# A change to a kernel

A Trainium2 kernel in Tile for eight cores. Each change is traced through the code before it is run; then its result is given, and at the end why.

## The inputs

From the reference program:

~~~python
kernel_name = 'mk_hybrid_d1_jaxref_r8_c76305'
~~~

The reference program's inputs, by name, type and shape, before any split over the cores:

~~~text
L0_attn_a_x: bfloat16 [4, 1024, 128]
L0_attn_a_Wq: bfloat16 [128, 128]
L0_attn_a_bq: bfloat16 [128]
L0_attn_a_Wk: bfloat16 [128, 128]
L0_attn_a_bk: bfloat16 [128]
L0_attn_a_Wv: bfloat16 [128, 128]
L0_attn_a_bv: bfloat16 [128]
L0_attn_a_Wo: bfloat16 [128, 128]
L0_attn_a_bo: bfloat16 [128]
L0_attn_a_layerscale: bfloat16 [128]
L0_attn_b_Wq: bfloat16 [128, 1024]
L0_attn_b_Wk: bfloat16 [128, 1024]
L0_attn_b_Wv: bfloat16 [128, 1024]
L0_attn_b_Wo: bfloat16 [1024, 128]
L0_ffn_ln_g: bfloat16 [128]
L0_ffn_ln_b: bfloat16 [128]
L0_ffn_router_w: bfloat16 [128, 8]
L0_ffn_eg: bfloat16 [8, 128]
L0_ffn_eb: bfloat16 [8, 128]
L0_ffn_W1: bfloat16 [8, 128, 512]
L0_ffn_b1: bfloat16 [8, 512]
L0_ffn_W2: bfloat16 [8, 128, 512]
L0_ffn_b2: bfloat16 [8, 512]
L0_ffn_Wo: bfloat16 [8, 512, 128]
L0_ffn_bo: bfloat16 [8, 128]
~~~

## The kernel

This version passes the check below.

~~~python
import math
import concourse.bass as bass
import concourse.tile as tile
import concourse.dve_ops as dops
from concourse import mybir
F32 = mybir.dt.float32
BF = mybir.dt.bfloat16
FP16 = mybir.dt.float16
ALU = mybir.AluOpType
ACT = mybir.ActivationFunctionType
AX = mybir.AxisListType
PSUM = bass.MemoryType.PSUM
EPS = 1e-5
def input_shard_spec():
    return {"L0_attn_a_x": (("core_a", "core_b"), None, None)}
class K:
    pass
def rsqrt(nc, c, out, var, n):
    nc.vector.tensor_scalar(out, var, EPS, None, ALU.add)
    nc.gpsimd.tensor_tensor(out, out, c.nhalf[:, 0:n], ALU.pow)
def stats(nc, pool, src, n, tag):
    st = pool.tile([128, n, 6], F32, name=f"st_{tag}", tag=f"st_{tag}")
    mv = pool.tile([128, n, 2], F32, name=f"mv_{tag}", tag=f"mv_{tag}")
    for i in range(n):
        nc.vector.bn_stats(st[:, i, :], src(i))
    for i in range(n):
        nc.vector.bn_aggr(mv[:, i, :], st[:, i, :])
    return mv
def ln_stats(nc, c, pool, src, n, tag):
    mv = stats(nc, pool, src, n, tag)
    rs = pool.tile([128, n], F32, name=f"rs_{tag}", tag=f"rs_{tag}")
    rsqrt(nc, c, rs[:], mv[:, :, 1], n)
    return mv, rs
def eye(nc, t, n=128):
    nc.gpsimd.memset(t, 0.0)
    nc.gpsimd.affine_select(out=t, in_=t, compare_op=ALU.not_equal, fill=1.0,
                            base=0, pattern=[[-1, n]], channel_multiplier=1)
def consts(nc, c, pool):
    c.idh = pool.tile([128, 128], FP16, name="idh")
    eye(nc, c.idh[:])
    c.cen = pool.tile([128, 128], FP16, name="cen")
    nc.vector.tensor_scalar(c.cen[:], c.idh[:], 1.0 / 128, None, ALU.subtract)
    c.nhalf = pool.tile([128, 16], F32, name="nhalf")
    nc.vector.memset(c.nhalf[:], -0.5)
    c.one = pool.tile([128, 16], F32, name="one")
    nc.vector.memset(c.one[:], 1.0)
    c.onesb = pool.tile([128, 128], BF, name="onesb")
    nc.vector.memset(c.onesb[:], 1.0)
def consts2(nc, c, pool):
    c.idb = pool.tile([128, 128], BF, name="idb")
    nc.gpsimd.tensor_copy(c.idb[:], c.idh[:])
    c.id32 = pool.tile([128, 128], F32, name="id32")
    nc.gpsimd.tensor_copy(c.id32[:], c.idh[:])
    c.ind = pool.tile([128, 16], BF, name="ind")
    nc.gpsimd.memset(c.ind[:], 1.0)
    nc.gpsimd.affine_select(out=c.ind[:], in_=c.ind[:], compare_op=ALU.is_ge, fill=0.0,
                            base=7, pattern=[[8, 16]], channel_multiplier=-1)
    c.m0 = pool.tile([128, 8, 16], F32, name="m0")
    nc.gpsimd.memset(c.m0[:], 1.0)
    nc.gpsimd.memset(c.m0[:, :, 0:1], 0.0)
    c.rr, c.d1 = [], []
    for k in range(2):
        c.rr.append(pool.tile([128, 8, 16], F32, name=f"rr{k}"))
        c.d1.append(pool.tile([128, 8, 16], F32, name=f"d1{k}"))
        nc.gpsimd.memset(c.rr[k][:], 0.0)
        nc.gpsimd.memset(c.d1[k][:], 0.0)
    c.sel = pool.tile([128, 8, 128], BF, name="sel")
    nc.gpsimd.tensor_copy(c.sel[:].rearrange("p g (j r) -> p (g j) r", r=8), c.idb[:, :, None].to_broadcast([128, 128, 8]))
def attn_a(tc, nc, c, ins, par, g):
    P = "L0_attn_a_"
    x = ins[P + "x"]
    with tc.tile_pool(name="aa", bufs=1) as p, tc.tile_pool(name="aaps", bufs=1, space=PSUM) as pp:
        xb = p.tile([128, 8, 128], BF, name="xb")
        W4 = p.tile([128, 4, 128], BF, name="W4")
        nc.sync.dma_start(out=xb[:, 0:4, :], in_=x[0, bass.ds(par * 512, 512), :].rearrange("(p i) d -> p i d", i=4))
        for j, n in enumerate(("Wq", "Wk", "Wv", "Wo")):
            nc.scalar.dma_start(out=W4[:, j, :], in_=ins[P + n][:, :])
        nc.sync.dma_start(out=xb[:, 4:8, :], in_=x[0, bass.ds((1 - par) * 512, 512), :].rearrange("(p i) d -> p i d", i=4))
        bcol = p.tile([128, 5], BF, name="bcol")
        for j, n in enumerate(("bq", "bk", "bv", "bo", "layerscale")):
            nc.sync.dma_start(out=bcol[:, j:j + 1], in_=ins[P + n][:, None])
        c.load_rest()
        sg = p.tile([128, 1], F32, name="sg")
        nc.scalar.activation(sg[:], c.one[:, 0:1], ACT.Sqrt)
        epst = p.tile([128, 1], F32, name="epst")
        nc.vector.memset(epst[:], EPS)
        nlog = p.tile([128, 1], F32, name="nlog")
        nc.vector.memset(nlog[:], -math.log(1024.0))
        ws = p.tile([128, 3], F32, name="ws")
        nc.vector.tensor_reduce(ws[:], W4[:, 0:3, :], AX.X, ALU.add)
        cv = p.tile([128, 3], F32, name="cv")
        nc.vector.tensor_sub(cv[:], bcol[:, 0:3], ws[:])
        nc.vector.tensor_scalar(cv[:], cv[:], 1.0 / 128, None, ALU.mult)
        b32 = p.tile([128, 2], F32, name="b32")
        nc.vector.tensor_copy(b32[:], bcol[:, 3:5])
        Wc = p.tile([128, 4, 128], FP16, name="Wc")
        for j in range(3):
            nc.vector.tensor_scalar(Wc[:, j, :], W4[:, j, :], cv[:, j:j + 1], None, ALU.add)
        nc.gpsimd.tensor_scalar(Wc[:, 3, :], W4[:, 3, :], b32[:, 1:2], None, ALU.mult)
        wps = pp.tile([128, 4, 128], F32, name="wps", tag="t2")
        for j in range(4):
            nc.tensor.matmul(wps[:, j, :], Wc[:, j, :], c.cen[:] if j < 2 else c.idh[:], start=True, stop=True)
        WT = p.tile([128, 4, 128], FP16, name="WT")
        nc.scalar.copy(WT[:], wps[:])
        st = p.tile([128, 8, 6], F32, name="st")
        mv = p.tile([128, 8, 2], F32, name="mv")
        rs = p.tile([128, 8], F32, name="rs")
        xn = p.tile([128, 8, 128], FP16, name="xn")
        xnT = p.tile([128, 8, 128], FP16, name="xnT")
        for h in range(2):
            for i in range(4 * h, 4 * h + 4):
                nc.vector.bn_stats(st[:, i, :], xb[:, i, :])
            for i in range(4 * h, 4 * h + 4):
                nc.vector.bn_aggr(mv[:, i, :], st[:, i, :])
            r = rs[:, 4 * h:4 * h + 4]
            nc.scalar.activation(r, mv[:, 4 * h:4 * h + 4, 1], ACT.Sqrt, bias=epst[:])
            nc.vector.reciprocal(r, r)
            for i in range(4 * h, 4 * h + 4):
                nc.vector.tensor_scalar(xn[:, i, :], xb[:, i, :], mv[:, i, 0:1], rs[:, i:i + 1], ALU.subtract, ALU.mult)
            tp = pp.tile([128, 4, 128], FP16, name="tp", tag=("t", "w2")[h])
            for i in range(4):
                nc.tensor.transpose(tp[:, i, :], xn[:, 4 * h + i, :], c.idh[:])
            nc.scalar.activation(xnT[:, 4 * h:4 * h + 4, :], tp[:], ACT.Identity, bias=c.one[:, 0:1])
        nc.scalar.activation(sg[:], rs[:, 4:5], ACT.Sigmoid)
        consts2(nc, c, g)
        dbo = p.tile([128, 128], FP16, name="dbo")
        nc.gpsimd.tensor_scalar(dbo[:], c.idh[:], b32[:, 0:1], b32[:, 1:2], ALU.mult, ALU.mult)
        qk = p.tile([128, 3, 512], FP16, name="qk")
        sq = p.tile([128, 3, 512], BF, name="sq")
        qps = pp.tile([128, 4, 128], F32, name="qps", tag="w", bufs=2)
        for i in range(4):
            nc.tensor.matmul(qps[:, i, :], xnT[:, i, :], WT[:, 0, :], start=True, stop=True)
        qt = p.tile([128, 4, 128], FP16, name="qt")
        nc.scalar.copy(qt[:], qps[:])
        qmv, qv = ln_stats(nc, c, p, lambda i: qps[:, i, :], 4, "q")
        qdg = p.tile([128, 4, 128], FP16, name="qdg")
        for i in range(4):
            nc.vector.tensor_scalar(qdg[:, i, :], c.idh[:], qv[:, i:i + 1], None, ALU.mult)
        v = p.tile([128, 8, 128], BF, name="v")
        kv = pp.tile([128, 8], F32, name="kv", tag="w3")
        rks = [p.tile([128, 4], F32, name=f"rk{h}") for h in range(2)]
        for h in range(2):
            kps = pp.tile([128, 512], F32, name="kps", tag="w", bufs=2)
            nc.tensor.matmul(kps[:], WT[:, 1, :], xnT[:, 4 * h:4 * h + 4, :], start=True, stop=True)
            nc.scalar.activation(sq[:, 1 + h, :], kps[:], ACT.Square)
            nc.vector.tensor_copy(qk[:, 1 + h, :], kps[:])
            for i in range(4):
                nc.tensor.matmul(kv[:, 4 * h + i:4 * h + i + 1], sq[:, 1 + h, i * 128:(i + 1) * 128], c.onesb[:, 0:1], start=True, stop=True)
            r = rks[h][:]
            nc.vector.tensor_scalar(r, kv[:, 4 * h:4 * h + 4], 128.0 * EPS, None, ALU.add)
            nc.gpsimd.tensor_tensor(r, r, c.nhalf[:, 0:4], ALU.pow)
        qT = pp.tile([128, 4, 128], F32, name="qT", tag="w2")
        for i in range(4):
            nc.tensor.matmul(qT[:, i, :], qt[:, i, :], qdg[:, i, :], start=True, stop=True)
        nc.vector.tensor_copy(qk[:, 0, :].rearrange("p (a b) -> p a b", a=4), qT[:])
        for h in range(2):
            vp = pp.tile([128, 4, 128], F32, name="vp", tag="t2")
            for i in range(4):
                nc.tensor.matmul(vp[:, i, :], xnT[:, 4 * h + i, :], WT[:, 2, :], start=True, stop=True)
            nc.scalar.copy(v[:, 4 * h:4 * h + 4, :], vp[:])
        at = p.tile([128, 8, 512], BF, name="at")
        oT = pp.tile([128, 512], F32, name="oT", tag="w2")
        bps = pp.tile([128, 128], F32, name="bps", tag="w3")
        nc.tensor.matmul(bps[:], c.onesb[:], dbo[:], start=True, stop=True)
        nc.vector.tensor_tensor(c.x1[:], xb[:, 0:4, :], bps[:, None, :].to_broadcast([128, 4, 128]), ALU.add)
        for k in range(8):
            s = pp.tile([128, 512], F32, name="s", tag="w", bufs=2)
            nc.tensor.matmul(s[:], qk[:, 1 + k // 4, (k % 4) * 128:(k % 4) * 128 + 128], qk[:, 0, :], start=True, stop=True)
            nc.scalar.activation(at[:, k, :], s[:], ACT.Sigmoid, bias=nlog[:], scale=rks[k // 4][:, k % 4:k % 4 + 1])
            nc.tensor.matmul(oT[:], v[:, k, :], at[:, k, :], start=(k == 0), stop=(k == 7))
        oTs = p.tile([128, 4, 128], BF, name="oTs")
        nc.vector.tensor_copy(oTs[:].rearrange("p a b -> p (a b)"), oT[:])
        pr = pp.tile([128, 4, 128], F32, name="pr", tag="t2")
        for i in range(4):
            nc.tensor.matmul(pr[:, i, :], oTs[:, i, :], WT[:, 3, :], start=True, stop=True)
        nc.vector.tensor_add(c.x1[:], c.x1[:], pr[:])
def ffn_dma(nc, c, ins, p, praw):
    P = "L0_ffn_"
    c.W1 = praw.tile([128, 8, 512], BF, name="W1")
    c.W2 = praw.tile([128, 8, 512], BF, name="W2")
    c.Wo = p.tile([128, 8, 4, 128], BF, name="Wo")
    c.e16 = p.tile([16, 128], BF, name="e16")
    nc.sync.dma_start(out=c.e16[0:8, :], in_=ins[P + "eg"][:, :])
    nc.sync.dma_start(out=c.e16[8:16, :], in_=ins[P + "eb"][:, :])
    c.b12 = p.tile([128, 2, 512], BF, name="b12")
    nc.vector.memset(c.b12[:], 0.0)
    nc.sync.dma_start(out=c.b12[0:8, 0, :], in_=ins[P + "b1"][:, :])
    nc.sync.dma_start(out=c.b12[0:8, 1, :], in_=ins[P + "b2"][:, :])
    for h in range(4):
        for t, n in ((c.W2, "W2"), (c.W1, "W1")):
            nc.sync.dma_start(out=t[:, 2 * h:2 * h + 2, :], in_=ins[P + n][2 * h:2 * h + 2].rearrange("e d h -> d e h"))
        if h == 0:
            c.rwb = p.tile([128, 8], BF, name="rwb")
            nc.sync.dma_start(out=c.rwb[:], in_=ins[P + "router_w"][:, :])
            c.gb = p.tile([1, 256], BF, name="gb")
            nc.sync.dma_start(out=c.gb[:, 0:128], in_=ins[P + "ln_g"][None, :])
            nc.sync.dma_start(out=c.gb[:, 128:256], in_=ins[P + "ln_b"][None, :])
    c.bo = p.tile([128, 128], BF, name="bo")
    nc.vector.memset(c.bo[:], 0.0)
    nc.sync.dma_start(out=c.bo[0:8, :], in_=ins[P + "bo"][:, :])
    for h in range(4):
        nc.sync.dma_start(out=c.Wo[:, 2 * h:2 * h + 2], in_=ins[P + "Wo"][2 * h:2 * h + 2].rearrange("e (p c) d -> p e c d", c=4))
def ffn_prep(nc, c, p, pp):
    c.rw = p.tile([128, 8], F32, name="rw")
    nc.gpsimd.tensor_copy(c.rw[:], c.rwb[:])
    c.lngb = p.tile([128, 2, 128], F32, name="lngb")
    gp = pp.tile([128, 256], F32, name="g", tag="h", bufs=6)
    nc.tensor.matmul(gp[:], c.onesb[0:1, :], c.gb[:], start=True, stop=True)
    nc.scalar.copy(c.lngb[:].rearrange("p a b -> p (a b)"), gp[:])
    t = pp.tile([128, 16], BF, name="tpe", tag="h", bufs=6)
    nc.tensor.transpose(t[:], c.e16[:], c.idb[0:16, 0:16])
    c.eT = p.tile([128, 16], F32, name="eT")
    nc.scalar.copy(c.eT[:], t[:])
    c.dT = p.tile([128, 8], F32, name="dT")
    nc.gpsimd.tensor_sub(c.dT[:], c.eT[:, 8:16], c.eT[:, 0:8])
    nc.gpsimd.tensor_scalar(c.dT[:], c.dT[:], 1.0 / 128, None, ALU.mult)
    c.b12s = p.tile([128, 2, 512], BF, name="b12s")
    nc.vector.tensor_scalar(c.b12s[:], c.b12[:], 1.0 / 128, None, ALU.mult)
    c.Wf = p.tile([128, 8, 2, 512], FP16, name="Wf")
def fold_weights(nc, c, p, pp):
    A = p.tile([128, 8, 128], FP16, name="A")
    for e in range(8):
        nc.gpsimd.tensor_scalar(A[:, e, :], c.idh[:], c.eT[:, e:e + 1], c.dT[:, e:e + 1], ALU.mult, ALU.add)
    for e in range(8):
        for j, W in ((1, c.W2), (0, c.W1)):
            w = pp.tile([128, 512], F32, name="wf", tag="h", bufs=6)
            nc.tensor.matmul(w[:], A[:, e, :], W[:, e, :], start=True, stop=False)
            nc.tensor.matmul(w[:], c.idb[:, e:e + 1].to_broadcast([128, 128]), c.b12s[:, j, :], start=False, stop=True)
            nc.scalar.copy(c.Wf[:, e, j, :], w[:])
def ffn(tc, nc, c, xin, xout, n, g):
    with tc.tile_pool(name=f"ff{n}", bufs=1) as p, tc.tile_pool(name=f"ffp{n}", bufs=1, space=PSUM) as pp:
        if n == 0:
            ffn_prep(nc, c, g, pp)
        mv = stats(nc, p, lambda i: xin[:, i, :], 4, "f0")
        r2 = p.tile([128, 4], F32, name="r2")
        nc.vector.tensor_scalar(r2[:], mv[:, :, 1], 1.0 + EPS, EPS * EPS, ALU.mult, ALU.add)
        nc.gpsimd.tensor_tensor(r2[:], r2[:], c.nhalf[:, 0:4], ALU.pow)
        xf = p.tile([128, 4, 128], F32, name="xf")
        for i in range(4):
            nc.vector.tensor_scalar(xf[:, i, :], xin[:, i, :], mv[:, i, 0:1], r2[:, i:i + 1], ALU.subtract, ALU.mult)
        nc.vector.tensor_mul(xf[:], xf[:], c.lngb[:, 0:1, :].to_broadcast([128, 4, 128]))
        nc.vector.tensor_add(xf[:], xf[:], c.lngb[:, 1:2, :].to_broadcast([128, 4, 128]))
        mv3, rs3 = ln_stats(nc, c, p, lambda i: xf[:, i, :], 4, "f3")
        xh = p.tile([128, 4, 128], FP16, name="xh")
        for i in range(4):
            nc.vector.tensor_scalar(xh[:, i, :], xf[:, i, :], mv3[:, i, 0:1], rs3[:, i:i + 1], ALU.subtract, ALU.mult)
        tp2 = pp.tile([128, 4, 128], FP16, name="tp2", tag="acc")
        for i in range(4):
            nc.tensor.transpose(tp2[:, i, :], xh[:, i, :], c.idh[:])
        xT = p.tile([128, 512], FP16, name="xT")
        nc.scalar.activation(xT[:].rearrange("p (a b) -> p a b", a=4), tp2[:], ACT.Identity, bias=c.one[:, 0:1])
        tp = pp.tile([128, 4, 128], F32, name="tp", tag="y")
        for i in range(4):
            nc.tensor.transpose(tp[:, i, :], xf[:, i, :], c.id32[:])
        xfT = p.tile([128, 4, 128], F32, name="xfT")
        nc.scalar.copy(xfT[:], tp[:])
        lgp = pp.tile([128, 4, 8], F32, name="lgp", tag="y")
        for i in range(4):
            nc.tensor.matmul(lgp[:, i, :], xfT[:, i, :], c.rw[:], start=True, stop=True)
        lg = p.tile([128, 4, 8], F32, name="lg")
        nc.vector.tensor_copy(lg[:], lgp[:])
        top = p.tile([128, 4, 8], F32, name="top")
        for i in range(4):
            nc.vector.max(top[:, i, :], lg[:, i, :])
        th = p.tile([128, 4], F32, name="th")
        g2 = p.tile([128, 4], F32, name="g2")
        nc.vector.tensor_sub(g2[:], top[:, :, 0], top[:, :, 1])
        nc.scalar.activation(th[:], g2[:], ACT.Tanh, scale=0.5)
        nc.vector.tensor_scalar(g2[:], th[:], -0.5, 0.5, ALU.mult, ALU.add)
        gate = p.tile([128, 4, 8], F32, name="gate")
        m1 = p.tile([128, 4, 8], F32, name="m1")
        bc = lambda t: t.to_broadcast([128, 4, 8])
        nc.vector.tensor_tensor(gate[:], lg[:], bc(top[:, :, 1:2]), ALU.is_ge)
        nc.vector.tensor_tensor(m1[:], lg[:], bc(top[:, :, 0:1]), ALU.is_ge)
        nc.vector.tensor_tensor(gate[:], gate[:], bc(g2[:, :, None]), ALU.mult)
        nc.vector.tensor_tensor(m1[:], m1[:], bc(th[:, :, None]), ALU.mult)
        nc.vector.tensor_add(gate[:], gate[:], m1[:])
        dg = p.tile([128, 8, 4, 128], FP16, name="dg")
        for e in range(8):
            nc.gpsimd.tensor_tensor(dg[:, e], c.idh[:, None, :].to_broadcast([128, 4, 128]),
                                    gate[:, :, e:e + 1].to_broadcast([128, 4, 128]), ALU.mult)
        if n == 0:
            fold_weights(nc, c, p, pp)
        acc = pp.tile([128, 4, 128], F32, name="acc", tag="acc")
        def second(e, hd):
            y = pp.tile([128, 4, 128], F32, name="y", tag="y")
            nc.tensor.matmul(y[:], c.idb[:, e:e + 1].to_broadcast([128, 128]), c.bo[:, None, :].to_broadcast([128, 4, 128]), start=True, stop=False, skip_group_check=True)
            for i in range(4):
                for k in range(4):
                    nc.tensor.matmul(y[:, i, :], hd[:, k, i * 128:(i + 1) * 128], c.Wo[:, e, k, :], start=False, stop=(k == 3), skip_group_check=True)
            yc = p.tile([128, 4, 128], FP16, name="yc", tag="yc", bufs=2)
            nc.vector.tensor_scalar(yc[:], y[:], 10000.0, -10000.0, ALU.min, ALU.max)
            return yc
        def gated(e, yc):
            for i in range(4):
                nc.tensor.matmul(acc[:, i, :], dg[:, e, i, :], yc[:, i, :], start=(e == 0 and i == 0), stop=(e == 7), skip_group_check=True)
        def layer1(st, j):
            e, kk = st // 2, st % 2
            ts = []
            for k in range(2):
                t = pp.tile([128, 512], F32, name=f"h{j}", tag="h", bufs=6)
                nc.tensor.matmul(t[:], c.Wf[:, e, j, :].rearrange("p (q k) -> p k q", k=4)[:, 2 * kk + k, :], xT[:], start=True, stop=True)
                ts.append(t)
            return ts
        def clipped(h2):
            cr = p.tile([128, 2, 512], FP16, name="cr", tag="cr", bufs=2)
            for k in range(2):
                nc.scalar.copy(cr[:, k, :], h2[k][:])
            cl = p.tile([128, 2, 512], FP16, name="cl", tag="cl", bufs=3)
            nc.vector.tensor_scalar(cl[:], cr[:], 20.0, -20.0, ALU.min, ALU.max)
            return cl
        cl = clipped(layer1(0, 1))
        hd, phd, yc = None, None, None
        for st in range(16):
            e, kk = st // 2, st % 2
            if kk == 0:
                phd, hd = hd, p.tile([128, 4, 512], FP16, name="hd", tag="hd", bufs=3)
            sl = p.tile([128, 2, 512], FP16, name="sl", tag="sl", bufs=3)
            nc.scalar.activation(sl[:], cl[:], ACT.Silu)
            if st < 15:
                cl = clipped(layer1(st + 1, 1))
            h1 = layer1(st, 0)
            for k in range(2):
                nc.vector.custom_op(dops.TENSOR_MUL_SAT, out=hd[:, 2 * kk + k, :], in0=h1[k][:], in1=sl[:, k, :], s0=10000.0, s1=-10000.0)
            if phd is not None:
                if kk == 0:
                    yc = second(e - 1, phd)
                else:
                    gated(e - 1, yc)
        prev = hd
        gated(7, second(7, prev))
        nc.vector.tensor_add(xout[:], xin[:], acc[:])
def weights_of(nc, c, pw, Mv, rL, rr, d1, tmp):
    nc.vector.tensor_tensor(rr[:, :, 0:15], Mv[:, :, 0:15], rL[:, :, 0:15], ALU.mult)
    nc.vector.tensor_copy(d1[:, :, 15], rL[:, :, 15])
    nc.vector.tensor_tensor_scan(tmp[:, ::-1], rr[:].rearrange("p a b -> p (a b)")[:, ::-1],
                                 d1[:].rearrange("p a b -> p (a b)")[:, ::-1], 0.0, ALU.mult, ALU.add)
def flash(tc, nc, c, p, KT, QT, V, oT, stat):
    ET = mybir.EngineType
    ND = {7: (6, 6)}
    with tc.tile_pool(name="abw", bufs=1) as pw, tc.tile_pool(name="abp1", bufs=1, space=PSUM) as pp, \
            tc.manual_schedule(engines={ET.PE, ET.Activation, ET.DVE, ET.Pool}):
        st = {}
        def S(i, t):
            if i >= 8:
                return
            if t == 0:
                st[i] = K()
                st[i].E = pw.tile([128, 2, 8, 512], BF, name="E", tag="E", bufs=3)
            s = pp.tile([128, 2, 512], F32, name="s", tag="s", bufs=2)
            for h in range(2):
                nc.tensor.matmul(s[:, h, :], KT[64 * h:64 * h + 64, i, t * 128:(t + 1) * 128],
                                 QT[64 * h:64 * h + 64, i, :], start=True, stop=True)
            st[i].s = getattr(st[i], "s", {})
            st[i].s[t] = s
        def ex(i, t):
            nc.scalar.activation(st[i].E[:, :, t, :], st[i].s[t][:], ACT.Exp, scale=0.125)
        def Lsum(i, t):
            k = st[i]
            if t == 0:
                k.L = pp.tile([128, 8, 16], F32, name="L", tag="L")
            for h in range(2):
                for q in range(4):
                    nc.tensor.matmul(k.L[:, 4 * h + q, :], k.E[:, h, t, q * 128:(q + 1) * 128], c.ind[:],
                                     start=(t == 0 and h == 0 and q == 0), stop=(t == 7), skip_group_check=True)
        def mx(i, t):
            k = st[i]
            if t == 1:
                k.m = pw.tile([128, 2, 512], BF, name="m", tag="m", bufs=2)
                nc.vector.tensor_tensor(k.m[:], k.E[:, :, 0, :], k.E[:, :, 1, :], ALU.max)
            elif t > 1:
                nc.vector.tensor_tensor(k.m[:], k.m[:], k.E[:, :, t, :], ALU.max)
        def lnL(k):
            k.lL = pw.tile([128, 8, 16], F32, name="lL", tag="lL", bufs=2)
            nc.scalar.activation(k.lL[:], k.L[:], ACT.Ln)
        def recL(k):
            k.rL = pw.tile([128, 8, 16], F32, name="rL", tag="rL", bufs=2)
            nc.scalar.activation(k.rL[:], k.lL[:], ACT.Exp, scale=-1.0)
        def tpm(k):
            k.tp = pp.tile([128, 8, 128], BF, name="tpm", tag="x")
            for g in range(8):
                nc.tensor.transpose(k.tp[:, g, :], k.m[:, g // 4, (g % 4) * 128:(g % 4) * 128 + 128], c.idb[:])
        def runmax(i, k):
            bm = pw.tile([128, 128], F32, name="bm", tag="bm", bufs=2)
            nc.vector.tensor_reduce(bm[:], k.tp[:].rearrange("q g (j r) -> q (g j) r", r=8), AX.X, ALU.max)
            k.M = pw.tile([128, 8, 16], F32, name="M", tag="M", bufs=2)
            nc.vector.tensor_tensor_scan(k.M[:].rearrange("p a b -> p (a b)"), c.m0[:].rearrange("p a b -> p (a b)"), bm[:], 0.0, ALU.mult, ALU.max)
            nc.gpsimd.tensor_copy(stat[:, i, :, 0], k.M[:, :, 0])
            nc.gpsimd.tensor_copy(stat[:, i, :, 1], k.M[:, :, 15])
        def wts(i, k):
            k.w = pw.tile([128, 128], BF, name="w", tag="w", bufs=2)
            weights_of(nc, c, pw, k.M, k.rL, c.rr[i % 2], c.d1[i % 2], k.w)
        def wtr(k):
            k.wtp = pp.tile([128, 128], BF, name="wtp", tag="x")
            nc.tensor.transpose(k.wtp[:], k.w[:], c.idb[:])
        def wTc(k):
            k.wT = pw.tile([128, 128], BF, name="wT", tag="wT", bufs=2)
            nc.scalar.copy(k.wT[:], k.wtp[:])
        def expand(k, h):
            wp = pp.tile([128, 4, 128], F32, name="wp", tag="x")
            for q in range(4):
                nc.tensor.matmul(wp[:, q, :], c.sel[:, 4 * h + q, :], k.wT[:], start=True, stop=True)
            k.wp = wp
        def wcopy(k, h):
            k.wsb = getattr(k, "wsb", {})
            k.wsb[h] = pw.tile([128, 512], BF, name="wsb", tag="wsb", bufs=4)
            nc.scalar.copy(k.wsb[h][:], k.wp[:].rearrange("p a b -> p (a b)"))
        def mulD(i, k, h):
            n = ND.get(i, (5, 4))[h]
            if h == 0:
                k.PD = pw.tile([128, 2, 6, 512], FP16, name="PD", tag="PD", bufs=2)
            nc.vector.tensor_tensor(k.PD[:, h, 0:n], k.E[:, h, 0:n], k.wsb[h][:, None, :].to_broadcast([128, n, 512]), ALU.mult)
        def mulP(i, k, h, t):
            n = ND.get(i, (5, 4))[h]
            k.PP = getattr(k, "PP", {})
            if t < n:
                return
            k.PP[h, t] = pw.tile([128, 512], FP16, name="PP", tag="PP", bufs=10)
            nc.gpsimd.tensor_tensor(k.PP[h, t][:], k.E[:, h, t], k.wsb[h][:], ALU.mult)
        def PV(i, t):
            k = st[i]
            if t == 0:
                k.o = pp.tile([128, 512], F32, name="ops", tag="o", bufs=2)
            for h in range(2):
                r = k.PP[h, t][:] if (h, t) in k.PP else k.PD[:, h, t]
                nc.tensor.matmul(k.o[64 * h:64 * h + 64, :], V[:, t, (2 * i + h) * 64:(2 * i + h + 1) * 64], r, start=(t == 0), stop=(t == 7))
        S(0, 0)
        for i in range(11):
            for t in range(8):
                if t < 7:
                    S(i, t + 1)
                else:
                    S(i + 1, 0)
                if i < 8:
                    ex(i, t)
                a, b, d = st.get(i - 1), st.get(i - 2), st.get(i - 3)
                if a is not None and t == 0:
                    Lsum(i - 1, 7)
                    mx(i - 1, 7)
                if i < 8:
                    if t == 2:
                        Lsum(i, 0)
                    if t >= 2:
                        Lsum(i, t - 1)
                    if t >= 1:
                        mx(i, t - 1)
                if a is not None:
                    if t == 0:
                        tpm(a)
                        lnL(a)
                    if t == 1:
                        recL(a)
                        runmax(i - 1, a)
                    if t == 2:
                        wts(i - 1, a)
                    if t == 4:
                        wtr(a)
                        wTc(a)
                    if t == 5:
                        expand(a, 0)
                        wcopy(a, 0)
                    if t == 6:
                        mulD(i - 1, a, 0)
                        mulP(i - 1, a, 0, 5)
                        expand(a, 1)
                        wcopy(a, 1)
                    if t == 7:
                        mulD(i - 1, a, 1)
                        mulP(i - 1, a, 1, 4)
                        mulP(i - 1, a, 1, 5)
                        mulP(i - 1, a, 0, 6)
                        mulP(i - 1, a, 1, 6)
                        mulP(i - 1, a, 0, 7)
                        mulP(i - 1, a, 1, 7)
                if b is not None and t >= 1:
                    PV(i - 2, t - 1)
                if d is not None and t == 0:
                    PV(i - 3, 7)
                    nc.scalar.copy(oT[:, i - 3, :], d.o[:])
def flash_shifted(tc, nc, c, p, KT, QT, V, oT):
    with tc.tile_pool(name="abw2", bufs=1) as pw, tc.tile_pool(name="abp3", bufs=1, space=PSUM) as pp:
        for i in range(8):
            def scores(t, last):
                s = pp.tile([128, 2, 512], F32, name="s2", tag="s")
                for h in range(2):
                    nc.tensor.matmul(s[:, h, :], KT[64 * h:64 * h + 64, i, t * 128:(t + 1) * 128],
                                     QT[64 * h:64 * h + 64, i, :], start=True, stop=last, skip_group_check=True)
                return s
            mx = pw.tile([128, 2, 512], F32, name="mx2", tag="mx")
            for t in range(8):
                s = scores(t, True)
                if t == 0:
                    nc.vector.tensor_copy(mx[:], s[:])
                else:
                    nc.vector.tensor_tensor(mx[:], mx[:], s[:], ALU.max)
            mq = pw.tile([128, 8], F32, name="mq", tag="mq")
            for g in range(8):
                tp = pp.tile([128, 128], F32, name="tpf", tag="x")
                nc.tensor.transpose(tp[:], mx[:, g // 4, (g % 4) * 128:(g % 4) * 128 + 128], c.id32[:])
                nc.vector.tensor_reduce(mq[:, g:g + 1], tp[:], AX.X, ALU.max)
            mb = pw.tile([128, 8], BF, name="mb", tag="mb")
            nc.vector.tensor_scalar(mb[:], mq[:], -1.0, None, ALU.mult)
            mt = pp.tile([8, 128], BF, name="mt", tag="x")
            nc.tensor.transpose(mt[:], mb[:], c.idb[:])
            mT = pw.tile([8, 128], BF, name="mT", tag="mT")
            nc.vector.tensor_copy(mT[:], mt[:])
            E = pw.tile([128, 2, 8, 512], BF, name="E2", tag="E")
            for t in range(8):
                s = scores(t, False)
                for g in range(8):
                    nc.tensor.matmul(s[:, g // 4, (g % 4) * 128:(g % 4) * 128 + 128], c.idb[0:8, g:g + 1].to_broadcast([8, 128]), mT[:],
                                     start=False, stop=True, skip_group_check=True)
                nc.scalar.activation(E[:, :, t, :], s[:], ACT.Exp, scale=0.125)
            L = pp.tile([128, 8, 16], F32, name="L2", tag="L")
            for h in range(2):
                for q in range(4):
                    for t in range(8):
                        nc.tensor.matmul(L[:, 4 * h + q, :], E[:, h, t, q * 128:(q + 1) * 128], c.ind[:], start=(t == 0), stop=(t == 7))
            m = pw.tile([128, 2, 512], BF, name="m2", tag="m")
            nc.vector.tensor_tensor(m[:], E[:, :, 0, :], E[:, :, 1, :], ALU.max)
            for t in range(2, 8):
                nc.vector.tensor_tensor(m[:], m[:], E[:, :, t, :], ALU.max)
            tp = pp.tile([128, 8, 128], BF, name="tpm2", tag="x")
            for g in range(8):
                nc.tensor.transpose(tp[:, g, :], m[:, g // 4, (g % 4) * 128:(g % 4) * 128 + 128], c.idb[:])
            bm = pw.tile([128, 128], F32, name="bm2", tag="bm")
            nc.vector.tensor_reduce(bm[:], tp[:].rearrange("q g (j r) -> q (g j) r", r=8), AX.X, ALU.max)
            M = pw.tile([128, 8, 16], F32, name="M2", tag="M")
            nc.vector.tensor_tensor_scan(M[:].rearrange("p a b -> p (a b)"), c.m0[:].rearrange("p a b -> p (a b)"), bm[:], 0.0, ALU.mult, ALU.max)
            rL = pw.tile([128, 8, 16], F32, name="rL2", tag="rL")
            nc.vector.tensor_scalar(rL[:], L[:], 1e-30, None, ALU.max)
            nc.vector.reciprocal(rL[:], rL[:])
            w = pw.tile([128, 128], BF, name="w2", tag="w")
            weights_of(nc, c, pw, M, rL, c.rr[0], c.d1[0], w)
            wtp = pp.tile([128, 128], BF, name="wtp2", tag="x")
            nc.tensor.transpose(wtp[:], w[:], c.idb[:])
            wT = pw.tile([128, 128], BF, name="wT2", tag="wT")
            nc.vector.tensor_copy(wT[:], wtp[:])
            o = pp.tile([128, 512], F32, name="o2", tag="o")
            Pm = pw.tile([128, 2, 8, 512], FP16, name="Pm2", tag="Pm")
            for h in range(2):
                wp = pp.tile([128, 4, 128], F32, name="wp2", tag="x")
                for q in range(4):
                    nc.tensor.matmul(wp[:, q, :], c.sel[:, 4 * h + q, :], wT[:], start=True, stop=True)
                wsb = pw.tile([128, 512], BF, name="wsb2", tag="wsb")
                nc.vector.tensor_copy(wsb[:], wp[:].rearrange("p a b -> p (a b)"))
                nc.vector.tensor_tensor(Pm[:, h], E[:, h], wsb[:, None, :].to_broadcast([128, 8, 512]), ALU.mult)
                for t in range(8):
                    nc.tensor.matmul(o[64 * h:64 * h + 64, :], V[:, t, (2 * i + h) * 64:(2 * i + h + 1) * 64], Pm[:, h, t, :], start=(t == 0), stop=(t == 7))
            nc.vector.tensor_copy(oT[:, i, :], o[:])
def attn_b(tc, nc, c, ins, xin, xout):
    P = "L0_attn_b_"
    with tc.tile_pool(name="ab", bufs=1) as p:
        Wq = c.Wqkv[:, 0]
        Wk = c.Wqkv[:, 1]
        Wv = c.Wqkv[:, 2]
        KT = p.tile([128, 8, 1024], FP16, name="KT")
        QT = p.tile([128, 8, 512], FP16, name="QT")
        V = p.tile([128, 8, 1024], FP16, name="V")
        with tc.tile_pool(name="ab0", bufs=1) as p0, tc.tile_pool(name="abp0", bufs=1, space=PSUM) as pp:
            gath = p0.tile([128, 8, 512], FP16, name="gath")
            xT = p0.tile([128, 512], FP16, name="xTb")
            xo = p0.tile([128, 2, 512], FP16, name="xo")
            mv, rs = ln_stats(nc, c, p, lambda i: xin[:, i, :], 4, "b0")
            xh = p0.tile([128, 4, 128], FP16, name="xhb")
            for i in range(4):
                nc.vector.tensor_scalar(xh[:, i, :], xin[:, i, :], mv[:, i, 0:1], rs[:, i:i + 1], ALU.subtract, ALU.mult)
            tp = pp.tile([128, 4, 128], FP16, name="tpx", tag="t")
            for i in range(4):
                nc.tensor.transpose(tp[:, i, :], xh[:, i, :], c.idh[:])
            qx = p0.tile([128, 512], FP16, name="qx")
            nc.scalar.copy(qx[:].rearrange("p (a b) -> p a b", a=4), tp[:])
            for i in range(4):
                nc.vector.tensor_copy(xT[:].rearrange("d (i m j r) -> d i j m r", i=4, m=2, j=8)[:, i],
                                      tp[:, i, :].rearrange("d (j m r) -> d j m r", j=8, m=2))
            with tc.collective(replica_groups=[list(range(8))], shared_outs=[gath[:]], sems=1) as cc:
                (recv,) = cc.sems
                inc = cc.remote_dma_broadcast_einops(gath[:], xT[:], remote_sem=recv, repeat="R p f -> S p R f")
                cc.wait_inc(recv, inc, acquire=[gath[:]])
            nc.sync.dma_start(out=xo[:], in_=gath[:, bass.ds(c.bat * 2, 2), :])
            xp = p0.tile([128, 8, 128], FP16, name="xp")
            for hb in range(2):
                nc.vector.tensor_copy(xp[:, :, hb * 64:(hb + 1) * 64], xo[:, hb, :].rearrange("d (t s) -> d t s", t=8))
            ev = [0]
            def evac(out, in_):
                ev[0] += 1
                (nc.scalar.copy if ev[0] % 2 else nc.vector.tensor_copy)(out, in_)
            for h2 in range(4):
                ps = pp.tile([128, 2, 512], F32, name="qp", tag="qp", bufs=3)
                for k in range(2):
                    hp = 2 * h2 + k
                    nc.tensor.matmul(ps[:, k, :], Wq[:, hp * 128:(hp + 1) * 128], qx[:], start=True, stop=True)
                evac(QT[:, 2 * h2:2 * h2 + 2, :], ps[:])
            for hp in range(8):
                ps = pp.tile([128, 2, 512], F32, name="kp", tag="qp", bufs=3)
                for hb in range(2):
                    nc.tensor.matmul(ps[:, hb, :], Wk[:, hp * 128:(hp + 1) * 128], xp[:, 4 * hb:4 * hb + 4, :], start=True, stop=True)
                evac(KT[:, hp, :].rearrange("p (a b) -> p a b", a=2), ps[:])
            for t in range(8):
                ps = pp.tile([128, 2, 512], F32, name="vp", tag="qp", bufs=3)
                for hb in range(2):
                    nc.tensor.matmul(ps[:, hb, :], xp[:, t, :], Wv[:, hb * 512:(hb + 1) * 512], start=True, stop=True)
                evac(V[:, t, :].rearrange("p (a b) -> p a b", a=2), ps[:])
        oT = p.tile([128, 8, 512], FP16, name="oT")
        stat = p.tile([128, 8, 8, 2], F32, name="stat")
        flag = p.tile([1, 1], mybir.dt.int32, name="flag")
        flash(tc, nc, c, p, KT, QT, V, oT, stat)
        with tc.tile_pool(name="abf", bufs=1, space=PSUM) as pp:
            ok = p.tile([128, 2], F32, name="ok")
            nc.vector.tensor_reduce(ok[:, 0:1], stat[:, :, :, 0].rearrange("p a b -> p (a b)"), AX.X, ALU.min)
            nc.vector.tensor_reduce(ok[:, 1:2], stat[:, :, :, 1].rearrange("p a b -> p (a b)"), AX.X, ALU.max)
            okb = p.tile([128, 2], BF, name="okb")
            nc.vector.tensor_scalar(okb[:, 0:1], ok[:, 0:1], 1e-20, None, ALU.is_ge)
            nc.vector.tensor_scalar(okb[:, 1:2], ok[:, 1:2], 1e20, None, ALU.is_le)
            fp = pp.tile([1, 2], F32, name="fp")
            nc.tensor.matmul(fp[:], c.onesb[:, 0:1], okb[:], start=True, stop=True)
            fs = p.tile([1, 1], F32, name="fs")
            nc.vector.tensor_reduce(fs[:], fp[:], AX.X, ALU.min)
            nc.vector.tensor_scalar(flag[:], fs[:], 127.5, None, ALU.is_lt)
        fv = nc.values_load(flag[0:1, 0:1], min_val=0, max_val=1)
        with tc.If(fv > 0):
            flash_shifted(tc, nc, c, p, KT, QT, V, oT)
        with tc.tile_pool(name="abp2", bufs=1, space=PSUM) as pp:
            y = pp.tile([128, 4, 128], F32, name="yb")
            for i in range(4):
                for hp in range(8):
                    nc.tensor.matmul(y[:, i, :], oT[:, hp, i * 128:(i + 1) * 128], c.Wob[:, hp, :], start=(hp == 0), stop=(hp == 7))
            nc.vector.tensor_add(xout[:], xin[:], y[:])
def kernel(tc, ins, outs):
    nc = tc.nc
    c = K()
    out = outs[0]
    pid = nc.partition_id()
    par = pid % 2
    c.bat = pid // 2
    with tc.tile_pool(name="glob", bufs=1) as g:
        consts(nc, c, g)
        c.x1 = g.tile([128, 4, 128], F32, name="x1")
        c.x2 = g.tile([128, 4, 128], F32, name="x2")
        c.Wqkv = g.tile([128, 3, 1024], BF, name="Wqkv")
        c.Wob = g.tile([128, 8, 128], BF, name="Wob")
        with tc.tile_pool(name="raw", bufs=1) as praw:
            def load_rest():
                ffn_dma(nc, c, ins, g, praw)
                for j, n in enumerate(("Wq", "Wk", "Wv")):
                    nc.sync.dma_start(out=c.Wqkv[:, j, :], in_=ins["L0_attn_b_" + n][:, :])
                nc.sync.dma_start(out=c.Wob[:], in_=ins["L0_attn_b_Wo"][:, :].rearrange("(a p) d -> p a d", p=128))
            c.load_rest = load_rest
            attn_a(tc, nc, c, ins, par, g)
            ffn(tc, nc, c, c.x1, c.x2, 0, g)
        attn_b(tc, nc, c, ins, c.x2, c.x1)
        ffn(tc, nc, c, c.x1, c.x2, 1, g)
        with tc.tile_pool(name="fin", bufs=1) as p:
            mine = p.tile([128, 512], BF, name="mine")
            nc.vector.tensor_copy(mine[:], c.x2[:].rearrange("p a b -> p (a b)"))
            every = p.tile([128, 8, 512], BF, name="every")
            with tc.collective(replica_groups=[list(range(8))], shared_outs=[every[:]], sems=1) as cc:
                (recv,) = cc.sems
                inc = cc.remote_dma_broadcast_einops(every[:], mine[:], remote_sem=recv, repeat="R p f -> S p R f")
                cc.wait_inc(recv, inc, acquire=[every[:]])
            ov = out[:, :, :].rearrange("b s d -> (b s) d").rearrange("(r p i) d -> p r (i d)", r=8, p=128)
            nc.sync.dma_start(out=ov, in_=every[:])
~~~

## The check

Each version is built for the chip and then run in the instruction-level simulator with its race detector on. The run must end, and the outputs must be finite and agree with the reference within bounds. A version can fail by a data race, a semaphore race, a deadlock, NaN or inf, wrong values, a read of memory that it has not written, or a refusal by the build. The simulator fills memory that was never written with NaN and refuses most reads of bytes that still belong to an earlier tile. Tile gives a tile its slot at its first write; tiles of one tag take their slots in the order in which the code first writes them, while other ready work may be reordered; a deadlock over slots is found when the kernel is built.

## Change 1, to the kernel above

~~~diff
--- before.py
+++ after.py
@@ -337,7 +337,7 @@
                                  d1[:].rearrange("p a b -> p (a b)")[:, ::-1], 0.0, ALU.mult, ALU.add)
 def flash(tc, nc, c, p, KT, QT, V, oT, stat):
     ET = mybir.EngineType
-    ND = {7: (6, 6)}
+    ND = {6: (6, 6), 7: (7, 6)}
     with tc.tile_pool(name="abw", bufs=1) as pw, tc.tile_pool(name="abp1", bufs=1, space=PSUM) as pp, \
             tc.manual_schedule(engines={ET.PE, ET.Activation, ET.DVE, ET.Pool}):
         st = {}
@@ -370,14 +370,11 @@
                 nc.vector.tensor_tensor(k.m[:], k.E[:, :, 0, :], k.E[:, :, 1, :], ALU.max)
             elif t > 1:
                 nc.vector.tensor_tensor(k.m[:], k.m[:], k.E[:, :, t, :], ALU.max)
-        def lnL(k):
-            k.lL = pw.tile([128, 8, 16], F32, name="lL", tag="lL", bufs=2)
-            nc.scalar.activation(k.lL[:], k.L[:], ACT.Ln)
         def recL(k):
             k.rL = pw.tile([128, 8, 16], F32, name="rL", tag="rL", bufs=2)
-            nc.scalar.activation(k.rL[:], k.lL[:], ACT.Exp, scale=-1.0)
+            nc.vector.reciprocal(k.rL[:], k.L[:])
         def tpm(k):
-            k.tp = pp.tile([128, 8, 128], BF, name="tpm", tag="x")
+            k.tp = pp.tile([128, 8, 128], BF, name="tpm", tag="x", bufs=2)
             for g in range(8):
                 nc.tensor.transpose(k.tp[:, g, :], k.m[:, g // 4, (g % 4) * 128:(g % 4) * 128 + 128], c.idb[:])
         def runmax(i, k):
@@ -391,27 +388,28 @@
             k.w = pw.tile([128, 128], BF, name="w", tag="w", bufs=2)
             weights_of(nc, c, pw, k.M, k.rL, c.rr[i % 2], c.d1[i % 2], k.w)
         def wtr(k):
-            k.wtp = pp.tile([128, 128], BF, name="wtp", tag="x")
+            k.wtp = pp.tile([128, 128], BF, name="wtp", tag="x", bufs=2)
             nc.tensor.transpose(k.wtp[:], k.w[:], c.idb[:])
         def wTc(k):
             k.wT = pw.tile([128, 128], BF, name="wT", tag="wT", bufs=2)
             nc.scalar.copy(k.wT[:], k.wtp[:])
         def expand(k, h):
-            wp = pp.tile([128, 4, 128], F32, name="wp", tag="x")
+            wp = pp.tile([128, 4, 128], F32, name="wp", tag="x", bufs=2)
             for q in range(4):
                 nc.tensor.matmul(wp[:, q, :], c.sel[:, 4 * h + q, :], k.wT[:], start=True, stop=True)
-            k.wp = wp
+            k.wp = getattr(k, "wp", {})
+            k.wp[h] = wp
         def wcopy(k, h):
             k.wsb = getattr(k, "wsb", {})
             k.wsb[h] = pw.tile([128, 512], BF, name="wsb", tag="wsb", bufs=4)
-            nc.scalar.copy(k.wsb[h][:], k.wp[:].rearrange("p a b -> p (a b)"))
+            nc.scalar.copy(k.wsb[h][:], k.wp[h][:].rearrange("p a b -> p (a b)"))
         def mulD(i, k, h):
-            n = ND.get(i, (5, 4))[h]
+            n = ND.get(i, (4, 4))[h]
             if h == 0:
-                k.PD = pw.tile([128, 2, 6, 512], FP16, name="PD", tag="PD", bufs=2)
+                k.PD = pw.tile([128, 2, 7, 512], FP16, name="PD", tag="PD", bufs=2)
             nc.vector.tensor_tensor(k.PD[:, h, 0:n], k.E[:, h, 0:n], k.wsb[h][:, None, :].to_broadcast([128, n, 512]), ALU.mult)
         def mulP(i, k, h, t):
-            n = ND.get(i, (5, 4))[h]
+            n = ND.get(i, (4, 4))[h]
             k.PP = getattr(k, "PP", {})
             if t < n:
                 return
@@ -420,7 +418,7 @@
         def PV(i, t):
             k = st[i]
             if t == 0:
-                k.o = pp.tile([128, 512], F32, name="ops", tag="o", bufs=2)
+                k.o = pp.tile([128, 512], F32, name="ops", tag="o")
             for h in range(2):
                 r = k.PP[h, t][:] if (h, t) in k.PP else k.PD[:, h, t]
                 nc.tensor.matmul(k.o[64 * h:64 * h + 64, :], V[:, t, (2 * i + h) * 64:(2 * i + h + 1) * 64], r, start=(t == 0), stop=(t == 7))
@@ -434,49 +432,46 @@
                 if i < 8:
                     ex(i, t)
                 a, b, d = st.get(i - 1), st.get(i - 2), st.get(i - 3)
-                if a is not None and t == 0:
-                    Lsum(i - 1, 7)
-                    mx(i - 1, 7)
+                if b is not None and t == 0:
+                    mulD(i - 2, b, 1)
+                if a is not None:
+                    if t == 0:
+                        Lsum(i - 1, 7)
+                        mx(i - 1, 7)
+                        recL(a)
+                    if t == 1:
+                        tpm(a)
+                    if t == 2:
+                        runmax(i - 1, a)
+                    if t == 3:
+                        wts(i - 1, a)
+                    if t == 5:
+                        wtr(a)
+                        wTc(a)
+                    if t == 6:
+                        expand(a, 0)
+                        expand(a, 1)
+                        wcopy(a, 0)
+                        wcopy(a, 1)
+                    if t == 7:
+                        mulD(i - 1, a, 0)
+                        for tt in range(4, 8):
+                            mulP(i - 1, a, 0, tt)
+                            mulP(i - 1, a, 1, tt)
                 if i < 8:
                     if t == 2:
                         Lsum(i, 0)
                     if t >= 2:
                         Lsum(i, t - 1)
-                    if t >= 1:
+                    if t >= 2:
                         mx(i, t - 1)
-                if a is not None:
-                    if t == 0:
-                        tpm(a)
-                        lnL(a)
+                if b is not None:
+                    for tt in {3: (0, 1), 4: (2,), 5: (3,), 6: (4,), 7: (5,)}.get(t, ()):
+                        PV(i - 2, tt)
+                if d is not None and t in (0, 1):
+                    PV(i - 3, 6 + t)
                     if t == 1:
-                        recL(a)
-                        runmax(i - 1, a)
-                    if t == 2:
-                        wts(i - 1, a)
-                    if t == 4:
-                        wtr(a)
-                        wTc(a)
-                    if t == 5:
-                        expand(a, 0)
-                        wcopy(a, 0)
-                    if t == 6:
-                        mulD(i - 1, a, 0)
-                        mulP(i - 1, a, 0, 5)
-                        expand(a, 1)
-                        wcopy(a, 1)
-                    if t == 7:
-                        mulD(i - 1, a, 1)
-                        mulP(i - 1, a, 1, 4)
-                        mulP(i - 1, a, 1, 5)
-                        mulP(i - 1, a, 0, 6)
-                        mulP(i - 1, a, 1, 6)
-                        mulP(i - 1, a, 0, 7)
-                        mulP(i - 1, a, 1, 7)
-                if b is not None and t >= 1:
-                    PV(i - 2, t - 1)
-                if d is not None and t == 0:
-                    PV(i - 3, 7)
-                    nc.scalar.copy(oT[:, i - 3, :], d.o[:])
+                        nc.scalar.copy(oT[:, i - 3, :], d.o[:])
 def flash_shifted(tc, nc, c, p, KT, QT, V, oT):
     with tc.tile_pool(name="abw2", bufs=1) as pw, tc.tile_pool(name="abp3", bufs=1, space=PSUM) as pp:
         for i in range(8):
@@ -548,9 +543,9 @@
                 for t in range(8):
                     nc.tensor.matmul(o[64 * h:64 * h + 64, :], V[:, t, (2 * i + h) * 64:(2 * i + h + 1) * 64], Pm[:, h, t, :], start=(t == 0), stop=(t == 7))
             nc.vector.tensor_copy(oT[:, i, :], o[:])
-def attn_b(tc, nc, c, ins, xin, xout):
+def attn_b(tc, nc, c, ins, p, xin, xout):
     P = "L0_attn_b_"
-    with tc.tile_pool(name="ab", bufs=1) as p:
+    if True:
         Wq = c.Wqkv[:, 0]
         Wk = c.Wqkv[:, 1]
         Wv = c.Wqkv[:, 2]
@@ -617,15 +612,18 @@
             fs = p.tile([1, 1], F32, name="fs")
             nc.vector.tensor_reduce(fs[:], fp[:], AX.X, ALU.min)
             nc.vector.tensor_scalar(flag[:], fs[:], 127.5, None, ALU.is_lt)
-        fv = nc.values_load(flag[0:1, 0:1], min_val=0, max_val=1)
-        with tc.If(fv > 0):
-            flash_shifted(tc, nc, c, p, KT, QT, V, oT)
-        with tc.tile_pool(name="abp2", bufs=1, space=PSUM) as pp:
-            y = pp.tile([128, 4, 128], F32, name="yb")
-            for i in range(4):
-                for hp in range(8):
-                    nc.tensor.matmul(y[:, i, :], oT[:, hp, i * 128:(i + 1) * 128], c.Wob[:, hp, :], start=(hp == 0), stop=(hp == 7))
-            nc.vector.tensor_add(xout[:], xin[:], y[:])
+        out_proj(tc, nc, c, oT, xin, xout)
+    def redo():
+        flash_shifted(tc, nc, c, p, KT, QT, V, oT)
+        out_proj(tc, nc, c, oT, xin, xout)
+    return flag, redo
+def out_proj(tc, nc, c, oT, xin, xout):
+    with tc.tile_pool(name="abp2", bufs=1, space=PSUM) as pp:
+        y = pp.tile([128, 4, 128], F32, name="yb")
+        for i in range(4):
+            for hp in range(8):
+                nc.tensor.matmul(y[:, i, :], oT[:, hp, i * 128:(i + 1) * 128], c.Wob[:, hp, :], start=(hp == 0), stop=(hp == 7))
+        nc.vector.tensor_add(xout[:], xin[:], y[:])
 def kernel(tc, ins, outs):
     nc = tc.nc
     c = K()
@@ -648,11 +646,17 @@
             c.load_rest = load_rest
             attn_a(tc, nc, c, ins, par, g)
             ffn(tc, nc, c, c.x1, c.x2, 0, g)
-        attn_b(tc, nc, c, ins, c.x2, c.x1)
-        ffn(tc, nc, c, c.x1, c.x2, 1, g)
+        c.x3 = g.tile([128, 4, 128], F32, name="x3")
+        with tc.tile_pool(name="ab", bufs=1) as p:
+            flag, redo = attn_b(tc, nc, c, ins, p, c.x2, c.x1)
+            ffn(tc, nc, c, c.x1, c.x3, 1, g)
+            fv = nc.values_load(flag[0:1, 0:1], min_val=0, max_val=1)
+            with tc.If(fv > 0):
+                redo()
+                ffn(tc, nc, c, c.x1, c.x3, 2, g)
         with tc.tile_pool(name="fin", bufs=1) as p:
             mine = p.tile([128, 512], BF, name="mine")
-            nc.vector.tensor_copy(mine[:], c.x2[:].rearrange("p a b -> p (a b)"))
+            nc.vector.tensor_copy(mine[:], c.x3[:].rearrange("p a b -> p (a b)"))
             every = p.tile([128, 8, 512], BF, name="every")
             with tc.collective(replica_groups=[list(range(8))], shared_outs=[every[:]], sems=1) as cc:
                 (recv,) = cc.sems
~~~

### Trace

1. The hunks in order.
   - `ND` gains key 6 and alters key 7.
   - `lnL` and tag `lL` go; `recL` becomes a VectorE reciprocal of PSUM tile `L`.
   - Tag `x` gets two slots, shared by `tpm`, `wtp` and `wp`. `k.wp` becomes a dict by `h`.
   - The default `n` becomes (4, 4) and `PD` widens to 7 in its third dimension.
   - Tag `o` drops to one slot.
   - The flash loop body is reordered.
   - `attn_b` takes `p` from outside and returns `flag, redo`; `out_proj` is split off.
   - `x3` is new. The `If` moves behind the second `ffn` and holds `redo()` and a third `ffn`.

2. PSUM banks in `flash`. `s` is 2·512·4 = 4096 bytes, two banks, times two slots = 4. `L` takes 1. `x` takes 2, since `tpm` is 8·128·2 = 2048 bytes and `wp` is 4·128·4 = 2048. `o` takes 1. The total is 8, which is all the Trainium skill's PSUM page gives, so it fits exactly. In the later `ffn` pools, `h` 6, `acc` 1 and `y` 1 also make 8, with `abp1`, `abf` and `abp2` closed by then.

3. Tag `o` with one slot: can `PV(i,0)` meet an unread predecessor? `PV(i-2,0)` is issued at t=3. Tile `o` of i-3 gets its last matmul from `PV(i-3, 6 + t)` at t=1, followed by `nc.scalar.copy(oT[:, i - 3, :], d.o[:])`. At i=3, `o(0)` is copied at t=1 and `o(1)` is written at t=3. At i=9, `o(6)` is copied and `o(7)` starts. At i=10, `d` is block 7, and its parts 6 and 7 finish. Parts 0..5 come at t=3..7, so all eight parts run once, in order, with start at 0 and stop at 7.

4. Tag `L`, one slot. `Lsum(i-1,7)` and `recL(a)` stand at t=0; the first write of the next `L` is `Lsum(i, 0)` at t=2. The reader precedes the next writer in program order. Only the first matmul has start, which clears the whole bank; the other columns overwrite on cleared bits and then accumulate. `L` has its bank alone.

5. Is `nc.vector.reciprocal(k.rL[:], k.L[:])` legal and equal in value? It has one PSUM input and a float32 SBUF output, which VectorE may do. The old pair computed exp(-ln L), the same quantity. `wts` reads `k.rL` at t=3, after the write at t=0. No `lL` reader is left.

6. Tag `x`, two slots, order per block: `tpm` (t=1), `wtp` (t=5), `wp0`, `wp1` (t=6).
   - `wp0` takes the `tpm` slot, free after `runmax` at t=2.
   - `wp1` takes the `wtp` slot, free after `wTc` at t=5.
   - The next `tpm` needs `wcopy(a,0)`, already issued at t=6.
   - Both `expand` calls precede both copies, and two slots hold them. `k.wp[h]` keeps the tiles apart.

7. Tag `E`, three slots. `ex(i,0)` needs `E(i-3)` free. Its last readers are `mulD(i-3,1)`, issued in trip i-1 at t=0, and `mulP(i-3, …)` in trip i-2 at t=7. For i=3 these are trips 2 and 1. Both precede `ex(3,0)`.

8. Tag `PP`, ten slots, now eight tiles per default block: does this lock up?
   - Block i+1 is issued in trip i+2 at t=7. By then `PV(i,4)` has been issued, so six tiles of block i (t = 5, 6, 7) are still to be read, and 6 + 8 = 14 exceeds 10.
   - The fifth new tile must await `PV(i,5)`, which the code issues later in the same t=7; the seventh must await `PV(i,6)` in trip i+3 at t=0. Thus the Pool engine waits for later PE instructions.
   - Does PE need Pool before those? `PV(i,5)` and `PV(i,6)` read block i's tiles only, produced earlier on Pool.
   - PE's work in between is `S(i+3,0)`, `Lsum(i+2,6)`, `S(i+3,1)` and `Lsum(i+2,7)`. Those need `ex(i+2, …)` on ScalarE, whose `E(i+2)` slot came from `E(i-1)`, read long before.
   - VectorE's `mulD(i+1, …)` needs `wsb` and `PD`, not these Pool results. `runmax`'s `M` slot needs Pool copies from two blocks earlier.
   - No edge returns to the waiting Pool instruction.
   - The old order had the same kind of wait in milder form: at t=7 four unread plus seven new made 11, one above ten. The new graph is acyclic in its own right, so the wait is a delay.

9. `PD`, two slots. `PD(i)` is first written in trip i+1 at t=7; `PD(i-2)` is last read by `PV(i-2,3)` in trip i at t=5. Block 6 uses six parts, read up to trip 8 at t=7, and no `PD(8)` exists. Block 7 uses n = (7, 6): `PD[:, 0, 0:7]` is in bounds; `mulP` makes (0,7), (1,6) and (1,7). Every (h, t) lies in exactly one of `PP` and `PD`. `mulD(i-2,b,1)` at t=0 precedes `PV(i-2,0)` at t=3.

10. `wsb`, four slots, two per block. The last readers, `mulD(.,1)` at t=0 and the block's `mulP` calls, come before the slot returns two blocks later. Pool may run late into the next trip, but its `mulP(i)` tail needs only `PV(i-1,6)` in trip i+2 at t=0, ahead of `wcopy(i+2, 0)` in trip i+3 at t=6.

11. `mx` from t>=2: the dropped call was `mx(i,0)`, which matched neither branch. `mx(i,1)` at t=2 writes `m`; `mx(i,7)` follows at the next t=0, and `tpm` at t=1 reads it complete. `runmax` at t=2 precedes `wts` at t=3, `wtr` at t=5 and `expand` at t=6.

12. SBUF in `flash`, per partition.
    - `abw`: E 49152, m 4096, PD 28672, PP 10240, wsb 4096, and rL, bm, M, w and wT together 4096; sum 100352.
    - `ab`: KT and V 16384 each, QT and oT 8192 each, stat 512, about 300 of small tiles; about 50000.
    - `glob` with `x3`: about 51500.
    - The total is about 202000 against about 208 KiB, a margin near 11 KB, beyond small padding. During `ffn`, about 46 KiB replaces the 98 KiB of `abw`, so keeping `ab` open fits.

13. `x3` and the later branch. `ffn(..., c.x1, c.x3, 1, g)` writes `x3`, leaving `x2` intact. `redo` runs `out_proj` with `xin` = `x2`, so the branch recomputes `x1` from the right residual rather than adding twice. `ffn(..., 2, g)` rewrites `x3`. The final copy reads `c.x3`, which is written unconditionally beforehand, so skipping the branch leaves no unwritten bytes.

14. Names and scopes. `out_proj` in `attn_b` sits outside the `abf` block, so its PSUM pool opens after that one closes. `redo` closes over `p`, `KT`, `QT`, `V` and `oT`, and runs within `with tc.tile_pool(name="ab"...)`. `flag` lives in the same pool when `values_load` reads it. For n=2, `ffn` skips `ffn_prep` and `fold_weights`, and `c.Wf`, `c.lngb` and `c.rw` stay in `g`. How Tile lowers an `ffn` inside an `If` is not printed; nothing in its operands is special to the branch.

15. Weighing. The riskiest new access is the eighth `PP` tile, which awaits a PE read issued in the next trip. It closes because `PV(i - 3, 6 + t)` depends on nothing that Pool does after that wait. No wrong index, unwritten read, overfull bank or lost residual was found. The forecast is that the version passes, with remaining doubt on the builder's handling of the longer slot waits and of the larger branch.

Verdict before the run: it passes the check (chance of passing: 83 in 100).

### Result

The version passed the check.

## Why change 1 passed

A near version read memory that it had not written, or went out of bounds:

~~~text
concourse.bass_interp.WorkerFailure: Worker process crashed during simulation: 1 (exit code 1), 2 (exit code 1), 3 (exit code 1), 4 (exit code 1), 5 (exit code 1), 6 (exit code 1), 7 (exit code 1), 8 (exit code 1)
Worker 1 raised RuntimeError: Attempt to read data for sbuf tensor PD_2595 (id: 296) accessed memory that's potentially conflicting with
- PD_2331 (line 409, id: 267)
(The other workers' errors are in this exception's `raised`, and on stderr.)
~~~

From that version to this one:

~~~diff
--- before.py
+++ after.py
@@ -433,9 +433,9 @@
                     ex(i, t)
                 a, b, d = st.get(i - 1), st.get(i - 2), st.get(i - 3)
+                if b is not None and t == 0:
+                    mulD(i - 2, b, 1)
                 if a is not None:
                     if t == 0:
                         Lsum(i - 1, 7)
-                        if b is not None:
-                            mulD(i - 2, b, 1)
                         mx(i - 1, 7)
                         recL(a)
~~~

The easiest place to break was the tail of the software pipeline. `st` holds blocks 0 to 7, so in trip 9 `a = st.get(8)` is `None` while `b` is block 7. Block 7's second `mulD` is due at t=0 of that trip, and the line that keeps it is `if b is not None and t == 0:` followed by `mulD(i - 2, b, 1)`, standing outside `if a is not None`.

In the near version the call sat inside the `a` guard. It ran in trips 2 to 8, for blocks 0 to 6, and was skipped in trip 9. `mulD(7, a, 0)` had written only `PD[:, 0, 0:7]`. With `ND` at (7, 6), `mulP` makes only tile (1,6) and (1,7) for head 1, so `PV(7, 0)` takes `k.PD[:, 1, 0]`, which nothing wrote. `PD` has two slots, so those bytes still belonged to the tile of two blocks before: `PD_2595` is likely block 7's and `PD_2331` likely block 5's.

The rule that refuses such a read is the checker's, stated with the check and in the message; the skipped call is from the code.

On a chip. No chip run of this version is shown, and a pass in the simulator leaves that open.

The trace in hindsight. The forecast was right, but the deciding edge was never run. Step 9 came nearest: it put `mulD(i-2,b,1)` at t=0 before `PV(i-2,0)` and showed that every (h, t) has one source, without testing the guard in trip 9, where `a` is `None`. Step 15 named the `PP` wait as riskiest instead; its count in step 8 holds (6 unread plus 8 new against 10 slots).

Step 12 is slightly off: "about 46 KiB" for `ffn` with n=1 comes to 45888 bytes before padding, about 45 KiB. The space verdict stands.

The pass settles, for the build, the `PP` slot waits and an `ffn` inside the `If`. Whether the branch was taken is not shown.

To carry over. When a software-pipelined loop delays one stage by a trip, run the drain trips by hand and check that the moved call is guarded by its own block's variable, not by that of the next block, which is `None` first.
